# A change to a kernel

A Trainium2 kernel in raw Bass. Each change is traced through the code before it is run; then its result is given, and at the end why.

## The inputs

From the reference program:

~~~python
kernel_name = 'mk_xattn_seq_d2_seqx_r8_70f1e6'
~~~

The reference program's inputs, by name, type and shape:

~~~text
x: float32 [32, 64, 256]
ctx_2048: float32 [32, 64, 256]
mask_BxS2_ik0: int32 [32, 64]
L0_xattn_q_w: float32 [256, 256]
L0_xattn_q_b: float32 [256]
L0_xattn_kv_w: float32 [256, 512]
L0_xattn_kv_b: float32 [512]
L0_xattn_out_w: float32 [256, 256]
L0_xattn_out_b: float32 [256]
L0_xattn_postnorm_w: float32 [256]
L0_xattn_mlp_w1: float32 [256, 1024]
L0_xattn_mlp_b1: float32 [1024]
L0_xattn_mlp_w2: float32 [1024, 256]
L0_xattn_mlp_b2: float32 [256]
L1_xattn_gamma: float32 [64]
L1_xattn_beta: float32 [64]
L1_xattn_Wq: float32 [512, 64]
L1_xattn_bq: float32 [512]
L1_xattn_Wkv: float32 [1024, 64]
L1_xattn_bkv: float32 [1024]
L1_xattn_Wo: float32 [64, 512]
L1_xattn_bo: float32 [64]
~~~

## The kernel

This version passes the check below. Parts that the changes do not touch are left out, as marked.

~~~python
from contextlib import ExitStack
import concourse.bass as bass
from concourse import mybir
F32 = mybir.dt.float32
F32R = mybir.dt.float32r
BF16 = mybir.dt.bfloat16
I32 = mybir.dt.int32
ALU = mybir.AluOpType
ACT = mybir.ActivationFunctionType
AX = mybir.AxisListType
NB = 32
GB = 4
NG = NB // GB
# ... lines 14 to 19 stand in the diff
SMW = 823
class Engine:
    def __init__(self, sem):
        self.sem = sem
        self.n = 0
        self.todo = []
        self.seen = {}
    def do(self, emit, *after, inc=True):
        waits = []
        for t in after:
            if t is None:
                continue
            sem, v = t
            if self.seen.get(id(sem), 0) < v:
                self.seen[id(sem)] = v
                waits.append((sem, v))
        if inc:
            self.n += 1
        self.todo.append((waits, emit, self.sem if inc else None, 1))
        return (self.sem, self.n)
    def dma(self, emit, sem, count, *after):
        self.do(emit, *after, inc=False)
        waits, emit, _, _ = self.todo[-1]
        self.todo[-1] = (waits, emit, sem, 16)
        return (sem, 16 * count)
    def play(self, eng):
        for waits, emit, sem, k in self.todo:
            for s, v in waits:
                eng.wait_ge(s, v)
            if emit is None:
                continue
            ins = emit(eng)
            if sem is not None:
                ins.then_inc(sem, k)
def build(nc, hT, xn_d, ctx_d, msk_d, qw_d, kvw_d, ow_d, w1_d, w2_d, l1_d, sm_d, out_d):
    with ExitStack() as es:
        def sb(name, shape, dt=F32):
            return es.enter_context(nc.sbuf_tensor(name, shape, dt))
        def sem(name):
            return es.enter_context(nc.semaphore(name))
        bank = [es.enter_context(nc.psum_tensor(f"bank{i}", [128, 512], F32)) for i in range(8)]
        PE, VE, SC, PO, SY = (Engine(sem(n)) for n in ("s_pe", "s_ve", "s_sc", "s_po", "s_sy"))
        small = sb("small", [128, SMW])
        def sm(name):
            a, n = SM[name]
            return small[:, a:a + n]
# ... lines 66 to 70 left out
        w2 = [sb(f"w2{i}", [128, 8, 256], F32R) for i in range(2)]
        MM = [sb(f"MM{i}", [128, 512], F32R) for i in range(2)]
        WS = sb("WS", [128, 512], F32R)
        uu = sb("uu", [128, 8])
        cbias = sb("cbias", [128, 1])
        obt = sb("obt", [128, 256])
        mski = sb("mski", [1, GB, 64], I32)
        mrow = [sb(f"mrow{i}", [128, GB, 128], BF16) for i in range(2)]
        onesb = sb("onesb", [128, 128], BF16)
        hraw = sb("hraw", [128, 2, GB, 128])
        hh = [sb(f"hh{i}", [128, 2, GB, 128], F32R) for i in range(2)]
        xnat = sb("xnat", [128, 2, 256])
        xo = sb("xo", [128, 2, 256])
        kT = sb("kT", [128, 2, GB, 128])
        qT = sb("qT", [128, 2, GB, 64])
        vv = sb("vv", [128, GB, 256])
        QDb = sb("QDb", [128, 2, 2, 8, 64])
        QD = [QDb[:, i] for i in range(2)]
        E0 = [sb(f"E0{i}", [128, 8, 128]) for i in range(2)]
        PT0 = sb("PT0", [128, 8, 128])
        nm0 = [sb(f"nm0{i}", [128, 8]) for i in range(2)]
        sum0 = [sb(f"sum0{i}", [128, 8]) for i in range(2)]
        rs0 = [sb(f"rs0{i}", [128, 8]) for i in range(2)]
        tmpo = [sb(f"tmpo{i}", [128, 2, 64]) for i in range(2)]
        AO = sb("AO", [128, 2, GB, 64])
        aos = [sb(f"aos{i}", [128, 2, GB, 64], F32R) for i in range(2)]
# ... lines 97 to 101 left out
        hm = sb("hm", [128, 8, 256])
        gs = [sb(f"gs{i}", [128, 4, 256], F32R) for i in range(2)]
        X1 = [sb(f"X1{i}", [128, 256]) for i in range(4)]
        craw = sb("craw", [128, GB, 256])
        CH = [sb(f"CH{i}", [128, GB, 256], F32R) for i in range(2)]
        CL = [sb(f"CL{i}", [128, GB, 256], F32R) for i in range(2)]
# ... lines 108 to 116 left out
        xnb = sb("xnb", [128, 2, 256])
        xnrm = [xnb[:, i] for i in range(2)]
        XS = [sb(f"XS{i}", [128, 256], F32R) for i in range(2)]
        QS = [sb(f"QS{i}", [128, 8, 256], F32R) for i in range(2)]
        VW = [sb(f"VW{i}", [128, 2, 512]) for i in range(2)]
        E1b = sb("E1b", [128, 4, 2, 256])
        E1 = [E1b[:, i] for i in range(4)]
        nm1 = [sb(f"nm1{i}", [128, 2]) for i in range(4)]
        sum1 = [sb(f"sum1{i}", [128, 2]) for i in range(4)]
        rs1 = [sb(f"rs1{i}", [128, 2]) for i in range(4)]
        PT1b = sb("PT1b", [128, 3, 2, 256])
        PT1 = [PT1b[:, i] for i in range(3)]
        sto = xnb[:, :, :]
        stk, stq = PT1b[:, 0:2], PT1b[:, 2]
        stw1 = hm[:, :, :].rearrange("p k n -> p (k n)").rearrange("p (k n) -> p k n", k=2)
# ... lines 132 to 152 stand in the diff
        def three(out, a, b, start, stop, *after, inc=False):
            mm(out, a[0], b[0], start, False, *after)
            mm(out, a[0], b[1], False, False)
            return mm(out, a[1], b[0], False, stop, inc=inc)
        def f(ap):
            return ap.bitcast(F32)
        d_sm, d_q, d_kv, d_o, d_w1, d_w2, d_l1, d_mk = (sem(n) for n in
                                                        ("d_sm", "d_q", "d_kv", "d_o", "d_w1", "d_w2", "d_l1", "d_mk"))
        d_h, d_x, d_c, d_out = sem("d_h"), sem("d_x"), sem("d_c"), [sem("d_out0"), sem("d_out1")]
        t_small = SY.dma(lambda e: e.dma_start(small[:, :], sm_d), d_sm, 1)
        free_hraw, free_x, free_craw = (), (), ()
        loads = {}
        def load_group(g, after_h=(), after_x=(), after_c=()):
            th = SY.dma(lambda e: e.dma_start(hraw[:, :, :, :], hT[g].rearrange("p (k b t) -> p k b t", k=2, b=GB)),
                        d_h, g + 1, *after_h)
            tx = SY.dma(lambda e: e.dma_start(xnat[:, :, :], xn_d[g].rearrange("(u p) s -> p u s", p=128)),
                        d_x, g + 1, *after_x)
            src = ctx_d[g * GB:(g + 1) * GB].rearrange("b c s -> c b s")
            SY.dma(lambda e: e.dma_start(craw[0:64, :, :], src), d_c, 2 * g + 1, *after_c)
            tc = SY.dma(lambda e: e.dma_start(craw[64:128, :, :], src), d_c, 2 * g + 2)
            tk_ = SY.dma(lambda e: e.dma_start(mski[:, :, :], msk_d[:, g * GB:(g + 1) * GB, :]), d_mk, g + 1)
            loads[g] = (th, tx, tc, tk_)
# ... lines 175 to 177 left out
        t_qw = SY.dma(lambda e: e.dma_start(stq[:, :, :], qw_d.rearrange("(k p) n -> p k n", p=128)), d_q, 1)
        t_ow = SY.dma(lambda e: e.dma_start(sto[:, :, :], ow_d.rearrange("(k p) n -> p k n", p=128)), d_o, 1)
        t_w1 = SY.dma(lambda e: e.dma_start(stw1[:, :, :], w1_d.rearrange("(k p) n -> p k n", p=128)), d_w1, 1)
        t_w2 = SY.dma(lambda e: e.dma_start(stage[:, :, :], w2_d.rearrange("(k p) n -> p k n", p=128)), d_w2, 1)
        t_l1 = SY.dma(lambda e: e.dma_start(l1w[:, :, :], l1_d.rearrange("w o n -> o w n")), d_l1, 1)
        def split(hi, lo, src, *after):
            t = VE.do(lambda e: e.tensor_copy(hi, src), *after)
            return VE.do(lambda e: e.tensor_tensor(lo, src, f(hi), ALU.subtract), t)
        t_ones = PO.do(lambda e: e.memset(onesb[:, :], 1.0))
        PO.do(lambda e: e.memset(mrow[0][:, :, :], 0.0))
        t_mz = PO.do(lambda e: e.memset(mrow[1][:, :, :], 0.0))
        t_hh0 = split(hh[0][:, :, :, :], hh[1][:, :, :, :], hraw[:, :, :, :], loads[0][0])
        t_wk = split(wk[0][:, :, :], wk[1][:, :, :], stk[:, 0, :, :], t_kvw)
        t_wv = split(wv[0][:, :, :], wv[1][:, :, :], stk[:, 1, :, :], t_kvw)
        t_wq = split(wq[0][:, :, :], wq[1][:, :, :], stq[:, :, :], t_qw)
# ... lines 193 to 204 stand in the diff
                        t_w1, t_small) for k in range(2)]
            ready["w1"] = split(w1[0][:, :, :], w1[1][:, :, :], stw1[:, :, :], *ts)
            ready["w2"] = split(w2[0][:, :, :], w2[1][:, :, :], stage[:, :, :], t_w2)
            yield
            W = l1w[:, :, :].rearrange("o w (h c) -> o w h c", h=8)
            def both(b, col, n, lhsT, rhs, start, stop, *after, inc=False):
# ... lines 211 to 224 stand in the diff
            for h in range(8):
                tU = both(bU, 8, 1, W[:, 3, h, :], bv[0:64, h:h + 1], False, h == 7, inc=h == 7)
# ... lines 227 to 243 stand in the diff
        def layer0(g):
            th, tx, tc, tkm = loads[g]
            t_mrow = VE.do(lambda e: e.tensor_scalar(mrow[g % 2][0:1, :, 0:64], mski[:, :, :], 0.0, NEG, ALU.is_equal,
                                                     ALU.mult), tkm, t_mz, qd_free[(GB - 1) % 2])
            if g == 0:
                thh = st["hh"]
            else:
                thh = split(hh[0][:, :, :, :], hh[1][:, :, :, :], hraw[:, :, :, :], th, *st["hh_free"])
# ... lines 252 to 293 stand in the diff
                [128, 2, 256]), ALU.add), tx, ready["obt"], *st["xo_free"])
            t_xb = PO.do(lambda e: e.tensor_tensor(xnat[:, :, :], xnat[:, :, :], sm("b2").unsqueeze(1).to_broadcast(
# ... lines 296 to 396 stand in the diff
                    ysq[:, :], yy[:, u, :], yy[:, u, :], 1.0 / 256, 0.0, ALU.mult, ALU.add, ss[:, u:u + 1]), t)
                t = tt
            t = VE.do(lambda e: e.tensor_scalar(rr[:, :], ss[:, :], 1e-6, None, ALU.add), t)
            t = PO.do(lambda e: e.tensor_tensor(rr[:, :], rr[:, :], sm("mh"), ALU.pow), t)
            yield
            for u in range(2):
# ... lines 403 to 456 stand in the diff
                                                         ALU.subtract), t1, *c_free[cs])
            yield
            if g + 1 < NG:
                load_group(g + 1, (thh,), (x1_ready[2 * g + 1],), (c_ready[g], t_mrow))
            yield
        xn_ready, qs_ready, vw_ready = {}, {}, {}
        xnrm_free, xs_free, qs_free, vw_free = [(), ()], [(), ()], [(), ()], [(), ()]
        def norm_pair(p):
# ... lines 465 to 481 stand in the diff
            t = VE.do(lambda e: e.tensor_tensor(mb[:, :], mu[:, :], aa[:, :], ALU.mult), t)
            t = VE.do(lambda e: e.tensor_tensor(bb[:, :], sm("beta"), mb[:, :], ALU.subtract), t)
            xn_ready[p] = VE.do(lambda e: e.tensor_scalar(xnrm[p % 2][:, :], x[:, :], aa[:, 0:1], bb[:, 0:1],
                                                          ALU.mult, ALU.add), t, *xnrm_free[p % 2])
            yield
        def prep(n):
            p, o, s, g, bg = n // 2, 64 * (n % 2), n % 2, n // GB, n % GB
            if n % 2 == 0:
# ... lines 490 to 542 stand in the diff
                t = mm(pb[:, i * 256:(i + 1) * 256], a, CL[g % 2][:, bg, :], False, True, inc=i == 1)
            if h == 7:
# ... lines 545 to 557 stand in the diff
            t = VE.do(lambda e: e.reciprocal(rs1[r][:, :], sum1[r][:, :]), hs["e", t_])
# ... lines 559 to 578 stand in the diff
            r3, s, c = t_ % 3, n % 2, 64 * (h % 2)
            o = OB[c:c + 64, s * 256:(s + 1) * 256]
            for j in range(2):
                t = mm(o, VW[s][:, j, h * 64:(h + 1) * 64], PT1[r3][:, j, :], h < 2 and j == 0, h >= 6 and j == 1,
                       hs["t", t_], vw_ready[n][j], o_free[0], inc=j == 1)
            pt1_free[r3] = t
            if h == 7:
                vw_free[s] = (t,)
                hs["v", n] = t
        def finish(n):
            p, a, s = n // 2, 64 * (n % 2), n % 2
            x = X1[p % 4]
            o = OB[:, s * 256:(s + 1) * 256]
            t = VE.do(lambda e: e.scalar_tensor_tensor(y1[p % 2][a:a + 64, :], o[a:a + 64, :], cbias[a:a + 64, 0:1],
                                                       x[a:a + 64, :], ALU.add, ALU.add), hs["v", n], yo_free[p % 2],
                      ready["u"])
            z = 64 - a
            t = VE.do(lambda e: e.tensor_tensor(y1[p % 2][a:a + 64, :], o[z:z + 64, :], y1[p % 2][a:a + 64, :],
                                                ALU.add), t, None)
            o_free[0] = t
            if s == 1:
# ... lines 600 to 643 stand in the diff
        def _(e):
            SY.play(e)
        @block.tensor
        def _(e):
            PE.play(e)
        @block.vector
        def _(e):
            VE.play(e)
        @block.scalar
        def _(e):
            SC.play(e)
        @block.gpsimd
        def _(e):
            PO.play(e)
def kernel(x, ctx_2048, mask_BxS2_ik0, L0_xattn_q_w, L0_xattn_q_b, L0_xattn_kv_w, L0_xattn_kv_b, L0_xattn_out_w,
# ... lines 659 to 667 left out
    h = np.concatenate([ctx, x], axis=1).reshape(NG, GB, 128, 2, 128)
    hT = asc(h.transpose(0, 4, 3, 1, 2)).reshape(NG, 128, 2 * GB * 128)
# ... lines 670 to 674 left out
    l1 = asc(np.stack([heads(L1_xattn_Wq), heads(wkv[0]), heads(wkv[1]), heads(np.asarray(L1_xattn_Wo).T)]))
# ... lines 676 to 679 left out
    put("qb", np.asarray(L0_xattn_q_b).reshape(2, 128).T)
    put("kb", kvb[:, 0].reshape(2, 128).T)
    put("vb", kvb[:, 1].reshape(2, 128).T)
    put("b1", np.asarray(L0_xattn_mlp_b1).reshape(8, 128).T)
    put("pw", np.asarray(L0_xattn_postnorm_w).reshape(2, 128).T)
# ... lines 685 to 690 left out
    put("bq", twice(np.asarray(L1_xattn_bq).reshape(8, 64).T))
    bkv = np.asarray(L1_xattn_bkv).reshape(2, 8, 64)
    put("bk", twice(bkv[0].T))
    put("bv", twice(bkv[1].T))
    p = np.arange(128)
    put("par", ((p[:, None] // 16) % 2 == np.arange(2)[None, :]).astype(np.float32))
    put("hm", (p[:, None] // 16 == np.arange(8)[None, :]).astype(np.float32))
# ... lines 698 to 701 left out
    put("avg", np.where(p[:, None] // 64 == p[None, :] // 64, np.float32(1 / 64), np.float32(0)))
    arrays = {
        "hT": hT, "xn": asc(x.reshape(NG, 256, 256)), "ctx": asc(ctx),
        "msk": asc(np.asarray(mask_BxS2_ik0)).reshape(1, NB, 64), "qw": asc(L0_xattn_q_w), "kvw": kvw,
        "ow": asc(L0_xattn_out_w), "w1": asc(L0_xattn_mlp_w1), "w2": asc(L0_xattn_mlp_w2), "l1": l1, "sm": small,
# ... lines 707 to 710 left out
    out = nc.dram_tensor("out_0", (NB, 64, 256), F32, kind="ExternalOutput").ap()
# ... lines 712 to 714 left out
~~~

## The check

Each version is built for the chip and then run in the instruction-level simulator with its race detector on. The run must end, and the outputs must be finite and agree with the reference within bounds. A version can fail by a data race, a semaphore race, a deadlock, NaN or inf, wrong values, a read of memory that it has not written, or a refusal by the build. The simulator fills memory that was never written with NaN and refuses most reads of bytes that still belong to an earlier tile.

## Change 1, to the kernel above

~~~diff
--- before.py
+++ after.py
@@ -14,6 +14,8 @@
 NH0 = 16
 NH1 = 8
 NEG = -1.0e30
+CFG = (105, 34, 2, 3, 4, 5, 6)
+PH = 1
 SM = dict(qb=(0, 2), kb=(2, 2), vb=(4, 2), b1=(6, 8), pw=(14, 2), gamma=(16, 1), beta=(17, 1),
           bo=(18, 1), bq=(19, 8), bk=(27, 8), bv=(35, 8), par=(43, 2), hm=(45, 8), ob=(53, 256), b2=(309, 256),
           ident=(565, 128), avg=(693, 128), mh=(821, 2))
@@ -132,21 +134,16 @@
         stage = QDb[:, :, :, :, :].rearrange("p a b c d -> p (a b c d)").rearrange("p (k n) -> p k n", k=8)
         l1w = E1b[0:64, :, :, :].rearrange("p w a n -> p w (a n)")
         y1 = [sb(f"y1{i}", [128, 256]) for i in range(2)]
-        class Ring:
+        class Banks:
             def __init__(self, banks):
-                self.banks = banks
-                self.free = [() for _ in banks]
-                self.i = 0
+                self.idle = [(b, ()) for b in banks]
             def take(self):
-                for _ in self.banks:
-                    k = self.i % len(self.banks)
-                    self.i += 1
-                    if self.free[k] is not None:
-                        break
-                fr, self.free[k] = self.free[k], None
-                return k, self.banks[k], fr
-        RS, RT, RG = Ring([bank[0], bank[1]]), Ring([bank[2], bank[3]]), Ring([bank[5], bank[6], bank[7]])
-        OB = bank[4]
+                b, after = self.idle.pop(0)
+                return b, after
+            def give(self, b, *after):
+                self.idle.append((b, after))
+        BK = Banks(bank[0:7])
+        OB = bank[7]
         def mm(out, lhsT, rhs, start, stop, *after, inc=False):
             return PE.do(lambda e: e.matmul(out, lhsT, rhs, start=start, stop=stop, skip_group_check=True), *after,
                          inc=inc)
@@ -193,12 +190,12 @@
         ready = {}
         def weights_late():
             ready["wo"] = split(wo[0][:, :, :], wo[1][:, :, :], sto[:, :, :], t_ow)
-            k, b, fr = RG.take()
+            b, fr = BK.take()
             vb = sm("vb")
             mm(b[:, 0:256], vb[:, 0:1].to_broadcast([128, 128]), sto[:, 0, :], True, False, t_ow, t_small, *fr)
             t = mm(b[:, 0:256], vb[:, 1:2].to_broadcast([128, 128]), sto[:, 1, :], False, True, inc=True)
             ready["obt"] = VE.do(lambda e: e.tensor_tensor(obt[:, :], b[:, 0:256], sm("ob"), ALU.add), t)
-            RG.free[k] = (ready["obt"],)
+            BK.give(b, ready["obt"])
             yield
             pw = sm("pw")
             ts = [VE.do(lambda e, k=k: e.tensor_scalar(stw1[:, k, :], stw1[:, k, :], pw[:, k:k + 1], None, ALU.mult),
@@ -211,14 +208,14 @@
                 for a in range(0, 128, 64):
                     t = mm(b[a:a + 64, col:col + n], lhsT, rhs, start, stop, *after, inc=inc and a == 64)
                 return t
-            k1, bM, f1 = RG.take()
+            bM, f1 = BK.take()
             for h in range(8):
                 tM = both(bM, h * 64, 64, W[:, 0, h, :], W[:, 1, h, :], h == 0, h == 7,
                         t_l1, *f1, inc=h == 7)
-            k2, bV, f2 = RG.take()
+            bV, f2 = BK.take()
             for h in range(8):
                 tV = both(bV, h * 64, 64, W[:, 2, h, :], W[:, 3, h, :], h == 0, h == 7, *f2, inc=h == 7)
-            k3, bU, f3 = RG.take()
+            bU, f3 = BK.take()
             bq, bv = sm("bq"), sm("bv")
             for h in range(8):
                 both(bU, h, 1, W[:, 1, h, :], bq[0:64, h:h + 1], h == 0, h == 7, t_small, *f3)
@@ -227,17 +224,18 @@
             t = VE.do(lambda e: e.tensor_scalar(MM[0][:, :], bM[:, :], 0.125, None, ALU.mult), tM)
             ready["M"] = VE.do(lambda e: e.scalar_tensor_tensor(MM[1][:, :], bM[:, :], 0.125, f(MM[0][:, :]),
                                                                 ALU.mult, ALU.subtract), t)
-            RG.free[k1] = (ready["M"],)
+            BK.give(bM, ready["M"])
             t1 = VE.do(lambda e: e.tensor_copy(WS[:, :], bV[:, :]), tV)
             ready["V"] = VE.do(lambda e: e.tensor_tensor(WS[64:128, :], bV[64:128, :], f(WS[64:128, :]),
                                                          ALU.subtract), t1)
-            RG.free[k2] = (ready["V"],)
+            BK.give(bV, ready["V"])
             VE.do(lambda e: e.tensor_scalar(uu[:, :], bU[:, 0:8], 0.125, None, ALU.mult), tU)
             ready["u"] = VE.do(lambda e: e.tensor_tensor(cbias[:, :], bU[:, 8:9], sm("bo"), ALU.add))
-            RG.free[k3] = (ready["u"],)
+            BK.give(bU, ready["u"])
             yield
         st = dict(hh=t_hh0, hh_free=(), kT_free=(), qT_free=(), vv_free=(), ao_free=(), aos_free=(), xo_free=(),
-                  yn_free=(), ynT_free=(), gs_free=(), hm_free=(), gl_free=())
+                  yn_free=(), ynT_free=(), hm_free=(), gl_free=())
+        st["gs_free", 0] = st["gs_free", 1] = None
         qd_free, e0_free, pt0_free = [None, None], [None, None], [None, None]
         x1_ready, x1_free = {}, [(), (), (), ()]
         c_ready, c_free = {}, [(), ()]
@@ -252,42 +250,46 @@
             t_xo = None
             tk = []
             for m in range(2):
-                k, b, fr = RG.take()
+                b, fr = BK.take()
                 for kt in range(2):
                     a = [w[:, kt, m * 128:(m + 1) * 128] for w in wk]
                     t = three(b[:, :], a, [x[:, kt, :, :] for x in hh], kt == 0, kt == 1, thh, t_wk, *fr, inc=kt == 1)
+                yield
                 kb = sm("kb")
                 tk.append(SC.do(lambda e, m=m, b=b: e.activation(kT[:, m, :, :], b[:, :].rearrange(
                     "p (b t) -> p b t", b=GB), ACT.Identity, bias=kb[:, m:m + 1], scale=1.0), t, t_small,
                     *st["kT_free"]))
-                RG.free[k] = (tk[-1],)
-                yield
-            k, b, fr = RG.take()
+                BK.give(b, tk[-1])
+                yield
+            b, fr = BK.take()
             for m in range(2):
                 for kt in range(2):
                     a = [w[:, kt, m * 128:(m + 1) * 128] for w in wq]
                     t = three(b[:, m * 256:(m + 1) * 256], a, [x[:, kt, :, 64:128] for x in hh],
                               m == 0 and kt == 0, kt == 1, t_wq, *fr, inc=kt == 1)
+            yield
             for m in range(2):
                 qb = sm("qb")
                 tq = VE.do(lambda e, m=m, b=b: e.tensor_scalar(
                     qT[:, m, :, :], b[:, m * 256:(m + 1) * 256].rearrange("p (b t) -> p b t", b=GB),
                     qb[:, m:m + 1], 0.0625, ALU.add, ALU.mult), t, t_small, *st["qT_free"])
-            RG.free[k] = (tq,)
+            BK.give(b, tq)
             yield
             tv = []
             for u in range(2):
-                k, b, fr = RG.take()
+                b, fr = BK.take()
                 for i in range(2):
                     for kt in range(2):
                         a = [x[:, kt, 2 * u + i, :] for x in hh]
                         t = three(b[:, i * 256:(i + 1) * 256], a, [w[:, kt, :] for w in wv],
                                   i == 0 and kt == 0, kt == 1, t_wv, *fr, inc=i == 1 and kt == 1)
+                tlast = t
+                yield
                 tv.append(SC.do(lambda e, u=u, b=b: e.copy(
                     vv[:, 2 * u:2 * u + 2, :], b[:, :].rearrange("p (b n) -> p b n", b=2)), t, *st["vv_free"]))
-                RG.free[k] = (tv[-1],)
-                yield
-            st["hh_free"] = (t,)
+                BK.give(b, tv[-1])
+                yield
+            st["hh_free"] = (tlast,)
             if g == 0:
                 yield from weights_late()
             t_xo = PO.do(lambda e: e.tensor_tensor(xo[:, :, :], xnat[:, :, :], obt[:, :].unsqueeze(1).to_broadcast(
@@ -296,101 +298,111 @@
                 [128, 2, 256]), ALU.add), t_xo)
             yield
             tAO, keep = [], {}
-            def at_q(b):
+            def at_q(b, m):
                 r = b % 2
-                for m in range(2):
-                    t = PO.do(lambda e, m=m: e.tensor_tensor(
-                        QD[r][:, m, :, :], qT[:, m, b, :].unsqueeze(1).to_broadcast([128, 8, 64]),
-                        sm("hm").unsqueeze(2).to_broadcast([128, 8, 64]), ALU.mult), tq, qd_free[r], ready["w2"])
-                keep["qd", b] = t
-            def at_s(b, m):
+                keep["qd", b] = PO.do(lambda e: e.tensor_tensor(
+                    QD[r][:, m, :, :], qT[:, m, b, :].unsqueeze(1).to_broadcast([128, 8, 64]),
+                    sm("hm").unsqueeze(2).to_broadcast([128, 8, 64]), ALU.mult), tq, qd_free[r], ready["w2"])
+            def s_mm(b, m):
                 r = b % 2
-                if True:
-                    k, pb, fr = RG.take()
-                    mm(pb[:, :], onesb[:, :], mrow[g % 2][:, b, :].unsqueeze(1).to_broadcast([128, 4, 128]), True, False,
-                       t_mrow, t_ones, keep["qd", b], tk[m], *fr)
-                    for j in range(4):
-                        t = mm(pb[:, j * 128:(j + 1) * 128], QD[r][:, m, 2 * j:2 * j + 2, :], kT[:, m, b, :],
-                               False, j == 3, inc=j == 3)
-                    if m == 1:
-                        qd_free[r] = t
-                    t = VE.do(lambda e, m=m, pb=pb: e.tensor_reduce(
-                        nm0[r][:, 4 * m:4 * m + 4], pb[:, :].rearrange("p (j t) -> p j t", j=4), AX.X, ALU.max,
-                        negate=True), t, e0_free[r])
-                    for j in range(4):
-                        jj = 4 * m + j
-                        t2 = SC.do(lambda e, j=j, jj=jj, pb=pb: e.activation(
-                            E0[r][:, jj, :], pb[:, j * 128:(j + 1) * 128], ACT.Exp, bias=nm0[r][:, jj:jj + 1],
-                            scale=1.0, accum_out=sum0[r][:, jj:jj + 1]), t, e0_free[r])
-                    RG.free[k] = (t2,)
-                    keep["e", b, m] = t2
-            def at_n(b):
+                pb, fr = BK.take()
+                mm(pb[:, :], onesb[:, :], mrow[g % 2][:, b, :].unsqueeze(1).to_broadcast([128, 4, 128]), True, False,
+                   t_mrow, t_ones, keep["qd", b], tk[m], *fr)
+                for j in range(4):
+                    t = mm(pb[:, j * 128:(j + 1) * 128], QD[r][:, m, 2 * j:2 * j + 2, :], kT[:, m, b, :],
+                           False, j == 3, inc=j == 3)
+                if m == 1:
+                    qd_free[r] = t
+                keep["s", b] = (pb, t)
+            def s_max(b, m):
                 r = b % 2
-                t = VE.do(lambda e: e.reciprocal(rs0[r][:, :], sum0[r][:, :]), keep["e", b, 1])
+                pb, t = keep["s", b]
+                keep["m", b] = VE.do(lambda e: e.tensor_reduce(
+                    nm0[r][:, 4 * m:4 * m + 4], pb[:, :].rearrange("p (j t) -> p j t", j=4), AX.X, ALU.max,
+                    negate=True), t, e0_free[r])
+            def s_exp(b, m):
+                r = b % 2
+                pb, t = keep["s", b]
+                for j in range(4):
+                    jj = 4 * m + j
+                    t2 = SC.do(lambda e, j=j, jj=jj: e.activation(
+                        E0[r][:, jj, :], pb[:, j * 128:(j + 1) * 128], ACT.Exp, bias=nm0[r][:, jj:jj + 1],
+                        scale=1.0, accum_out=sum0[r][:, jj:jj + 1]), keep["m", b], e0_free[r])
+                BK.give(pb, t2)
+                keep["e", b] = t2
+            def at_n(b, m):
+                r, c = b % 2, slice(4 * m, 4 * m + 4)
+                t = VE.do(lambda e: e.reciprocal(rs0[r][:, c], sum0[r][:, c]), keep["e", b])
                 keep["n", b] = PO.do(lambda e: e.tensor_tensor(
-                    E0[r][:, :, :], E0[r][:, :, :], rs0[r][:, :].unsqueeze(2).to_broadcast([128, 8, 128]),
+                    E0[r][:, c, :], E0[r][:, c, :], rs0[r][:, c].unsqueeze(2).to_broadcast([128, 4, 128]),
                     ALU.mult), t)
-            def at_t(b, m):
+            def t_mm(b, m):
                 r = b % 2
-                k, pb, fr = RG.take()
+                pb, fr = BK.take()
                 for j in range(4):
                     t = PE.do(lambda e, j=j: e.transpose(pb[:, j * 128:(j + 1) * 128], E0[r][:, 4 * m + j, :],
                                                          sm("ident")), keep["n", b], *fr, inc=j == 3)
                 if m == 1:
                     e0_free[r] = t
+                keep["tp", b] = (pb, t)
+            def t_ev(b, m):
+                pb, t = keep["tp", b]
                 tt = SC.do(lambda e: e.copy(PT0[:, 4 * m:4 * m + 4, :], pb[:, :].rearrange(
                     "p (j t) -> p j t", j=4)), t, pt0_free[0])
-                RG.free[k] = (tt,)
-                keep["t", b, m] = tt
-            def at_v(b):
-                r = b % 2
-                k, pb, fr = RG.take()
+                BK.give(pb, tt)
+                keep["t", b] = tt
+            def v_mm(b):
+                pb, fr = BK.take()
                 for m in range(2):
                     for j in range(4):
                         t = mm(pb[32 * j:32 * j + 32, m * 128:(m + 1) * 128],
                                vv[:, b, 128 * m + 32 * j:128 * m + 32 * j + 32], PT0[:, 4 * m + j, :],
-                               m == 0, m == 1, tv[b // 2], keep["t", b, 1], *fr, inc=m == 1 and j == 3)
+                               m == 0, m == 1, tv[b // 2], keep["t", b], *fr, inc=m == 1 and j == 3)
                 pt0_free[0] = t
+                keep["o", b] = (pb, t)
+            def v_ev(b, which):
+                r = b % 2
+                pb, t = keep["o", b]
                 o = pb[:, 0:256].rearrange("p (m h q) -> p m h q", m=2, h=2)
                 par = sm("par")
-                t2 = SC.do(lambda e: e.activation(tmpo[r][:, :, :], o[:, :, 0, :], ACT.Copy, bias=0.0,
-                                                  scale=par[:, 0:1]), t, keep.get(("ao", b - 2)))
+                if which == 0:
+                    keep["o2", b] = SC.do(lambda e: e.activation(tmpo[r][:, :, :], o[:, :, 0, :], ACT.Copy, bias=0.0,
+                                                                 scale=par[:, 0:1]), t, keep.get(("ao", b - 2)))
+                    return
                 t3 = VE.do(lambda e: e.scalar_tensor_tensor(AO[:, :, b, :], o[:, :, 1, :], par[:, 1:2],
-                                                            tmpo[r][:, :, :], ALU.mult, ALU.add), t2, *st["ao_free"])
-                RG.free[k] = (t3,)
+                                                            tmpo[r][:, :, :], ALU.mult, ALU.add), keep["o2", b],
+                           *st["ao_free"])
+                BK.give(pb, t3)
                 keep["ao", b] = t3
-            for i in range(GB + 3):
-                if i < GB:
-                    at_q(i)
-                if 0 <= i - 2 < GB:
-                    at_n(i - 2)
-                yield
-                for m in range(2):
-                    if 0 <= i - 1 < GB:
-                        at_s(i - 1, m)
-                        yield
-                if 0 <= i - 2 < GB:
-                    for m in range(2):
-                        at_t(i - 2, m)
-                    yield
-                    at_v(i - 2)
-                    yield
+            micro = {0: lambda b: at_q(b, 0), 1: lambda b: at_q(b, 1), 4: lambda b: s_mm(b, 0),
+                     5: lambda b: s_max(b, 0), 6: lambda b: s_exp(b, 0), 7: lambda b: (at_n(b, 0), s_mm(b, 1)),
+                     8: lambda b: s_max(b, 1), 9: lambda b: s_exp(b, 1), 10: lambda b: at_n(b, 1),
+                     12: lambda b: t_mm(b, 0), 13: lambda b: t_ev(b, 0), 14: lambda b: t_mm(b, 1),
+                     15: lambda b: t_ev(b, 1), 16: lambda b: v_mm(b), 17: lambda b: v_ev(b, 0),
+                     18: lambda b: v_ev(b, 1)}
+            OFF = 9
+            for i in range(OFF * (GB - 1) + max(micro) + 1):
+                for b in range(GB):
+                    if i - OFF * b in micro:
+                        micro[i - OFF * b](b)
+                yield
             st["qT_free"] = (keep["qd", GB - 1],)
             st["kT_free"] = (qd_free[(GB - 1) % 2],)
             st["vv_free"] = (pt0_free[0],)
             t = split(aos[0][:, :, :, :], aos[1][:, :, :, :], AO[:, :, :, :], keep["ao", GB - 1], *st["aos_free"])
             st["ao_free"] = (t,)
             yield
-            k, pb, fr = RG.take()
+            pb, fr = BK.take()
             for u in range(2):
                 for kt in range(2):
                     a = [x[:, kt, 2 * u:2 * u + 2, :] for x in aos]
                     t1 = three(pb[:, u * 256:(u + 1) * 256], a, [w[:, kt, :] for w in wo], u == 0 and kt == 0,
                                kt == 1, t, ready["wo"], *fr, inc=u == 1 and kt == 1)
             st["aos_free"] = (t1,)
+            yield
             t = VE.do(lambda e, pb=pb: e.tensor_tensor(yy[:, :, :], pb[:, :].rearrange("p (u n) -> p u n", u=2), xo[:, :, :],
                                                 ALU.add), t1, t_xo)
-            RG.free[k] = (t,)
+            BK.give(pb, t)
             st["xo_free"] = (t,)
             for u in range(2):
                 tt = VE.do(lambda e, u=u: e.tensor_tensor_reduce(
@@ -403,54 +415,64 @@
                 tn = VE.do(lambda e, u=u: e.tensor_scalar(yy[:, u, :], yy[:, u, :], rr[:, u:u + 1], None, ALU.mult),
                            t, *st["yn_free"])
             yield
-            k, pb, fr = RG.take()
+            pb, fr = BK.take()
             for kt in range(2):
                 for u in range(2):
                     t = PE.do(lambda e, kt=kt, u=u, pb=pb: e.transpose(pb[:, kt * 256 + u * 128:kt * 256 + u * 128 + 128],
                                                                 yy[:, u, kt * 128:(kt + 1) * 128], sm("ident")),
                               tn, *fr, inc=kt == 1 and u == 1)
             st["yn_free"] = (t,)
+            yield
             src = pb[:, :].rearrange("p (k t) -> p k t", k=2)
             t1 = SC.do(lambda e: e.copy(ynT[0][:, :, :], src), t, *st["ynT_free"])
             tT = VE.do(lambda e: e.tensor_tensor(ynT[1][:, :, :], src, f(ynT[0][:, :, :]), ALU.subtract), t1)
-            RG.free[k] = (tT,)
+            BK.give(pb, tT)
             yield
             b1 = sm("b1")
             for c in range(4):
-                k, pb, fr = RG.take()
+                pb, fr = BK.take()
                 for i in range(2):
                     m = 2 * c + i
                     for kt in range(2):
                         a = [w[:, kt, m * 128:(m + 1) * 128] for w in w1]
                         t = three(pb[:, i * 256:(i + 1) * 256], a, [x[:, kt, :] for x in ynT], i == 0 and kt == 0,
                                   kt == 1, tT, ready["w1"], *fr, inc=i == 1 and kt == 1)
+                st["ynT_free"] = (t,)
+                yield
                 th_ = VE.do(lambda e, c=c, pb=pb: e.tensor_tensor(
                     hm[:, 2 * c:2 * c + 2, :], pb[:, :].rearrange("p (i t) -> p i t", i=2),
                     b1[:, 2 * c:2 * c + 2].unsqueeze(2).to_broadcast([128, 2, 256]), ALU.add), t, *st["hm_free"])
-                RG.free[k] = (th_,)
-                yield
-            st["ynT_free"] = (t,)
+                BK.give(pb, th_)
+                yield
             tg = SC.do(lambda e: e.activation(hm[:, :, :], hm[:, :, :], ACT.Gelu_apprx_tanh), th_, *st["gl_free"])
             yield
-            k, pb, fr = RG.take()
-            for c in range(2):
-                t = VE.do(lambda e, c=c: e.tensor_copy(gs[0][:, :, :], hm[:, 4 * c:4 * c + 4, :]), tg, *st["gs_free"])
-                tgs = PO.do(lambda e, c=c: e.tensor_tensor(gs[1][:, :, :], hm[:, 4 * c:4 * c + 4, :],
-                                                           f(gs[0][:, :, :]), ALU.subtract), t)
-                yield
-                for u in range(2):
-                    for kt in range(4 * c, 4 * c + 4):
-                        a = [x[:, kt % 4, u * 128:(u + 1) * 128] for x in gs]
-                        t = three(pb[:, u * 256:(u + 1) * 256], a, [w[:, kt, :] for w in w2],
-                                  kt == 0 and u == 0, kt == 7, tgs, ready["w2"], *fr, inc=kt % 4 == 3)
-                st["gs_free"] = (t,)
-                yield
+            pb, fr = BK.take()
+            gs_ready = {}
+            for c in range(6):
+                if c < 4:
+                    z = slice(2 * (c % 2), 2 * (c % 2) + 2)
+                    t = VE.do(lambda e, c=c, z=z: e.tensor_copy(gs[0][:, z, :], hm[:, 2 * c:2 * c + 2, :]), tg,
+                              st["gs_free", c % 2])
+                    gs_ready[c] = PO.do(lambda e, c=c, z=z: e.tensor_tensor(
+                        gs[1][:, z, :], hm[:, 2 * c:2 * c + 2, :], f(gs[0][:, z, :]), ALU.subtract), t)
+                    yield
+                if c >= 2:
+                    d = c - 2
+                    for u in range(2):
+                        for kt in range(2 * d, 2 * d + 2):
+                            a = [x[:, kt % 4, u * 128:(u + 1) * 128] for x in gs]
+                            t = three(pb[:, u * 256:(u + 1) * 256], a, [w[:, kt, :] for w in w2], kt == 0 and u == 0,
+                                      kt == 7, gs_ready[d], ready["w2"], *fr, inc=kt % 2 == 1)
+                    st["gs_free", d % 2] = t
+                    yield
+            tgs = gs_ready[3]
+            yield
             st["hm_free"] = (tgs,)
             for u in range(2):
                 p = 2 * g + u
                 x1_ready[p] = VE.do(lambda e, u=u, p=p: e.tensor_tensor(
                     X1[p % 4][:, :], pb[:, u * 256:(u + 1) * 256], xnat[:, u, :], ALU.add), t, t_xb, *x1_free[p % 4])
-            RG.free[k] = (x1_ready[2 * g + 1],)
+            BK.give(pb, x1_ready[2 * g + 1])
             cs = g % 2
             t1 = VE.do(lambda e: e.tensor_copy(CH[cs][:, :, :], craw[:, :, :]), tc, *c_free[cs])
             c_ready[g] = PO.do(lambda e: e.tensor_tensor(CL[cs][:, :, :], craw[:, :, :], f(CH[cs][:, :, :]),
@@ -465,17 +487,19 @@
             x = X1[p % 4]
             t = VE.do(lambda e: e.bn_stats(st6[:, :], x[:, :]), x1_ready[p])
             tm = VE.do(lambda e: e.bn_aggr(mv[:, :], st6[:, :]), t)
-            k, pb, fr = RG.take()
+            yield
+            pb, fr = BK.take()
             t = mm(pb[:, 0:1], sm("avg"), mv[:, 0:1], True, True, tm, t_small, *fr, inc=True)
             yield
             tmu = VE.do(lambda e: e.tensor_copy(mu[:, :], pb[:, 0:1]), t)
             t = VE.do(lambda e: e.tensor_tensor(dd[:, :], mv[:, 0:1], mu[:, :], ALU.subtract), tmu)
             t = VE.do(lambda e: e.scalar_tensor_tensor(ee[:, :], dd[:, :], dd[:, 0:1], mv[:, 1:2], ALU.mult, ALU.add),
                       t)
+            yield
             t = mm(pb[:, 2:3], sm("avg"), ee[:, :], True, True, t, inc=True)
             yield
             t = VE.do(lambda e: e.tensor_scalar(rstd[:, :], pb[:, 2:3], 1e-5, None, ALU.add), t)
-            RG.free[k] = (t,)
+            BK.give(pb, t)
             t = PO.do(lambda e: e.tensor_tensor(rstd[:, :], rstd[:, :], sm("mh")[:, 0:1], ALU.pow), t)
             yield
             t = VE.do(lambda e: e.tensor_tensor(aa[:, :], rstd[:, :], sm("gamma"), ALU.mult), t)
@@ -490,53 +514,64 @@
                 yield from norm_pair(p)
             q = 64 - o
             xr = xnrm[p % 2]
+            yield
             t = SC.do(lambda e: e.copy(XS[s][o:o + 64, :], xr[o:o + 64, :]), xn_ready[p], *xs_free[s])
+            yield
             txs = VE.do(lambda e: e.tensor_tensor(XS[s][q:q + 64, :], xr[o:o + 64, :], f(XS[s][o:o + 64, :]),
                                                   ALU.subtract), t)
             if n % 2 == 1:
                 xnrm_free[p % 2] = (txs,)
             yield
+            yield
             ch, cl = CH[g % 2], CL[g % 2]
-            tv = []
-            for j in range(2):
-                k, pb, fr = RG.take()
-                mm(pb[:, :], ch[:, bg, j * 128:(j + 1) * 128], WS[:, :], True, False, ready["V"], c_ready[g], *fr)
-                t = mm(pb[:, :], cl[:, bg, j * 128:(j + 1) * 128], WS[:, :], False, True, inc=True)
-                E = (SC, VE)[j]
-                tv.append(E.do((lambda e, pb=pb: e.copy(VW[s][:, 0, :], pb[:, :])) if j == 0 else
-                               (lambda e, pb=pb: e.tensor_copy(VW[s][:, 1, :], pb[:, :])), t, *vw_free[s]))
-                RG.free[k] = (tv[-1],)
-            vw_ready[n] = tv
-            yield
             for c in range(2):
-                k, pb, fr = RG.take()
+                pb, fr = BK.take()
                 for i in range(2):
                     pr = 2 * c + i
                     sl = pb[:, i * 256:(i + 1) * 256]
                     mm(sl, MM[0][:, pr * 128:(pr + 1) * 128], XS[s][:, :], i == 0, False, txs, ready["M"],
                        ready["u"], *fr)
                     t = mm(sl, MM[1][:, pr * 128:(pr + 1) * 128], XS[s][:, :], False, True, inc=i == 1)
+                tlast = t
+                yield
+                yield
                 where = [(4 * c + j, 64 * (j % 2), pb[64 * (j % 2):64 * (j % 2) + 64, 256 * (j // 2):256 * (j // 2) + 256])
                          for j in range(4)]
-                for h, a, sl in where:
-                    th = SC.do(lambda e, h=h, a=a, sl=sl: e.activation(
-                        QS[s][a:a + 64, h, :], sl, ACT.Identity, bias=uu[a:a + 64, h:h + 1], scale=1.0),
-                        t, *qs_free[s])
-                for h, a, sl in where:
-                    z = 64 - a
-                    tl = VE.do(lambda e, h=h, a=a, z=z, sl=sl: e.scalar_tensor_tensor(
-                        QS[s][z:z + 64, h, :], sl, uu[a:a + 64, h:h + 1], f(QS[s][a:a + 64, h, :]), ALU.add,
-                        ALU.subtract), th, *qs_free[s])
-                    qs_ready[n, h] = tl
-                RG.free[k] = (tl,)
-                yield
-            xs_free[s] = (t,)
+                for d in range(2):
+                    for h, a, sl in where[2 * d:2 * d + 2]:
+                        th = SC.do(lambda e, h=h, a=a, sl=sl: e.activation(
+                            QS[s][a:a + 64, h, :], sl, ACT.Identity, bias=uu[a:a + 64, h:h + 1], scale=1.0),
+                            t, *qs_free[s])
+                    yield
+                for d in range(2):
+                    for h, a, sl in where[2 * d:2 * d + 2]:
+                        z = 64 - a
+                        tl = VE.do(lambda e, h=h, a=a, z=z, sl=sl: e.scalar_tensor_tensor(
+                            QS[s][z:z + 64, h, :], sl, uu[a:a + 64, h:h + 1], f(QS[s][a:a + 64, h, :]), ALU.add,
+                            ALU.subtract), th, *qs_free[s])
+                        qs_ready[n, h] = tl
+                    yield
+                BK.give(pb, tl)
+                yield
+            xs_free[s] = (tlast,)
+            tv = []
+            for j in range(2):
+                pb, fr = BK.take()
+                mm(pb[:, :], ch[:, bg, j * 128:(j + 1) * 128], WS[:, :], True, False, ready["V"], c_ready[g], *fr)
+                t = mm(pb[:, :], cl[:, bg, j * 128:(j + 1) * 128], WS[:, :], False, True, inc=True)
+                yield
+                E = (SC, VE)[j]
+                tv.append(E.do((lambda e, pb=pb: e.copy(VW[s][:, 0, :], pb[:, :])) if j == 0 else
+                               (lambda e, pb=pb: e.tensor_copy(VW[s][:, 1, :], pb[:, :])), t, *vw_free[s]))
+                BK.give(pb, tv[-1])
+            vw_ready[n] = tv
+            yield
         e1_free, pt1_free, hs = [None] * 4, [None] * 3, {}
         o_free, y1_free, yo_free = [None, None], [None, None], [None, None]
         def stage_s(t_):
             n, h = divmod(t_, 8)
             s, g, bg, r = n % 2, n // GB, n % GB, t_ % 4
-            k, pb, fr = RS.take()
+            pb, fr = BK.take()
             for i in range(2):
                 a = QS[s][:, h, i * 128:(i + 1) * 128]
                 mm(pb[:, i * 256:(i + 1) * 256], a, CH[g % 2][:, bg, :], i == 0, False, qs_ready[n, h], *fr)
@@ -545,13 +580,20 @@
                 qs_free[s] = (t,)
                 if bg == GB - 1:
                     hs["c", g] = t
-            t = VE.do(lambda e: e.tensor_reduce(nm1[r][:, :], pb[:, :].rearrange("p (i t) -> p i t", i=2), AX.X,
+            hs["s", t_] = (pb, t)
+        def stage_x(t_):
+            r = t_ % 4
+            pb, t = hs["s", t_]
+            hs["m", t_] = VE.do(lambda e: e.tensor_reduce(nm1[r][:, :], pb[:, :].rearrange("p (i t) -> p i t", i=2), AX.X,
                                                 ALU.max, negate=True), t, e1_free[r])
+        def stage_e(t_):
+            r = t_ % 4
+            pb, t = hs["s", t_]
             for i in range(2):
                 t2 = SC.do(lambda e, i=i: e.activation(E1[r][:, i, :], pb[:, i * 256:(i + 1) * 256], ACT.Exp,
                                                        bias=nm1[r][:, i:i + 1], scale=1.0,
-                                                       accum_out=sum1[r][:, i:i + 1]), t, e1_free[r])
-            RS.free[k] = (t2,)
+                                                       accum_out=sum1[r][:, i:i + 1]), hs["m", t_], e1_free[r])
+            BK.give(pb, t2)
             hs["e", t_] = t2
         def stage_n(t_):
             r = t_ % 4
@@ -559,20 +601,24 @@
             hs["n", t_] = PO.do(lambda e: e.tensor_tensor(
                 E1[r][:, :, :], E1[r][:, :, :], rs1[r][:, :].unsqueeze(2).to_broadcast([128, 2, 256]), ALU.mult), t)
         def stage_t(t_):
-            r, r3 = t_ % 4, t_ % 3
-            k, pb, fr = RT.take()
+            r = t_ % 4
+            pb, fr = BK.take()
             for j in range(2):
                 for i in range(2):
                     t = PE.do(lambda e, i=i, j=j: e.transpose(
                         pb[:, j * 256 + i * 128:j * 256 + i * 128 + 128], E1[r][:, i, j * 128:(j + 1) * 128],
                         sm("ident")), hs["n", t_], *fr, inc=i == 1 and j == 1)
             e1_free[r] = t
+            hs["tp", t_] = (pb, t)
+        def stage_u(t_):
+            r3 = t_ % 3
+            pb, t = hs["tp", t_]
             src = pb[:, :].rearrange("p (j t) -> p j t", j=2)
             if t_ % 4 == 3:
                 t2 = SC.do(lambda e: e.copy(PT1[r3][:, :, :], src), t, pt1_free[r3])
             else:
                 t2 = VE.do(lambda e: e.tensor_copy(PT1[r3][:, :, :], src), t, pt1_free[r3])
-            RT.free[k] = (t2,)
+            BK.give(pb, t2)
             hs["t", t_] = t2
         def stage_v(t_):
             n, h = divmod(t_, 8)
@@ -600,44 +646,51 @@
                 x1_free[p % 4] = (t,)
                 yo_free[p % 2] = SY.dma(lambda e: e.dma_start(out_d[2 * p:2 * p + 2].rearrange("b c s -> (b c) s"),
                                                               y1[p % 2][:, :]), d_out[p % 2], p // 2 + 1, t)
+        CH0, CH1, LE, LN, LT, LU, LV = CFG
+        left0, left1 = [], []
+        cnt=0
         for _ in layer0(0):
-            pass
+            cnt+=1
         for _ in prep(0):
             pass
-        bg0, bg1 = None, None
         T = NB * 8
-        n0 = 0
-        for t_ in range(T + 3):
+        stages = [(0, stage_s), (1, stage_x), (LE, stage_e), (LN, stage_n), (LT, stage_t), (LU, stage_u), (LV, stage_v)]
+        bg0, bg1, n0, done0, done1 = None, None, 100, 0, 0
+        for t_ in range(T + LV):
             n, h = divmod(t_, 8)
-            if t_ < T:
-                if h == 0 and n % GB == 0 and n // GB + 1 < NG:
+            if t_ < T and h == 0 and n % GB == 0:
+                if n // GB + 1 < NG:
                     if n // GB >= 1:
                         c_free[(n // GB + 1) % 2] = (hs["c", n // GB - 1],)
-                    bg0 = layer0(n // GB + 1)
-                stage_s(t_)
-            if 0 <= t_ - 1 < T:
-                stage_n(t_ - 1)
-            if bg0 is not None:
-                for _ in range(2):
-                    next(bg0, None)
-                if h == 7 and n % GB == GB - 2:
+                    bg0, done0 = layer0(n // GB + 1), 0
+            if t_ < T and h == 7 and n + 1 < NB:
+                pass
+            for i, (lag, step) in enumerate(stages):
+                if 0 <= t_ - lag < T:
+                    step(t_ - lag)
+                    if step is stage_v and (t_ - lag) % 8 == 7:
+                        finish((t_ - lag) // 8)
+                if bg0 is not None:
+                    at = 7 * (8 * (n % GB) + h) + i
+                    while done0 < CH0 * (at + 1) / 168:
+                        done0 += 1
+                        next(bg0, None)
+                if bg1 is not None and t_ < T:
+                    while done1 < CH1 * (7 * h + i - 7) / 42:
+                        done1 += 1
+                        next(bg1, None)
+                if step is stage_v and t_ < T and n + 1 < NB and h == 0:
+                    bg1, done1 = prep(n + 1), 0
+            if t_ < T and h == 7:
+                if bg1 is not None:
+                    for _ in bg1:
+                        left1.append(1)
+                    bg1 = None
+                if bg0 is not None and n % GB == GB - 2:
                     for _ in bg0:
-                        pass
+                        left0.append(1)
                     bg0 = None
-            if 0 <= t_ - 2 < T:
-                stage_t(t_ - 2)
-            if 0 <= t_ - 3 < T:
-                stage_v(t_ - 3)
-                if (t_ - 3) % 8 == 7:
-                    finish((t_ - 3) // 8)
-            if t_ < T and n + 1 < NB:
-                if h == 0:
-                    bg1 = prep(n + 1)
-                if h >= 1:
-                    next(bg1, None)
-                if h == 7:
-                    for _ in bg1:
-                        pass
+        print('LEFT', len(left0), len(left1), cnt)
         SY.do(None, (d_out[0], 16 * (NB // 4)), (d_out[1], 16 * (NB // 4)), inc=False)
         block = es.enter_context(nc.Block())
         @block.sync
~~~

### Trace

1. The hunks, in order.
   - `CFG`, `PH` are added.
   - `Ring` becomes `Banks`: a FIFO over bank[0:7], with `OB = bank[7]`.
   - `weights_late` moves to take/give.
   - `gs_free` is split into two keys.
   - Layer 0 gets yields between PE work and evacuation.
   - Layer-0 attention becomes a `micro` table with offset 9 (QD, E0, PT0, nm0, sum0, tmpo, AO).
   - The MLP uses gs in halves.
   - `norm_pair` and `prep` get more yields, and the VW block moves behind the QS block.
   - Layer 1 becomes seven stages with lags 0,1,2,3,4,5,6 (E1, nm1, PT1, VW).
   - The driver paces the two generators with `CH0=105`, `CH1=34`.

2. Can the new code deadlock? `do` waits only on tokens of instructions already appended. Appending order is therefore a topological order of every queue and wait. No cycle can form.

3. Can `self.idle.pop(0)` meet an empty list? In layer 1, stage_s holds t, t-1 and t-2 until stage_e: 3 banks, then 2. Stage_t adds one to the one that stage_u returns: 1, then 2. Layer 1 thus holds at most 4. `prep` gives before each take: 1. In the micro loop, image b holds a bank in slots 4-6, 7-9, 12-13, 14-15 and 16-18, and b+1 is shifted by 9. At i=13 `t_ev` gives before `s_mm` takes. At i=14 two are held, at i=16 two. The maximum is 4+1+2 = 7, exactly the pool. `weights_late` takes three while layer 0 runs alone. The list does not run empty.

4. Micro loop buffers. QD[r]: `s_mm(b,1)` at 7 sets `qd_free[r]`, and `at_q(b+2,0)` runs at 18. E0/nm0/sum0: `t_mm(b,1)` at 14 sets `e0_free[r]`, and `s_max(b+2,0)` runs at 23. PT0: `v_mm(b)` at 16 sets `pt0_free[0]`, and `t_ev(b+1,0)` runs at 22. tmpo: `v_ev(b-2,1)` falls at relative slot 0 of b, before slot 17. Each free token exists when it is read. `keep["s", b]` is replaced at slot 7, after `s_exp(b,0)` at 6 used it.

5. MLP halves: chunk c writes z = 0:2 or 2:4, and `gs_free[c%2]` is set by d=c-2 after c's own copy. For c=2 the copy reads `st["gs_free", 0]`, while d=0's matmuls are emitted later in the same trip. Is that a stale token? The copy of c=2 into gs[0][:,0:2] comes before the matmuls of d=0 that read kt%4=0,1. Step through: c=0 copy, c=1 copy, c=2 copy (slots 0:2 again), then the d=0 matmuls. These read slots that c=2 has already overwritten. They wait `gs_ready[0]`, a PO token earlier than c=2's. In group 0 `gs_free[0]` is None, so nothing orders c=2's VE copy into gs[0][:,0:2] against the PE reads of d=0. In a later group the token comes from the previous group's d=2, and does not cover them either. This is a fault: a chunk is overwritten before its reader is emitted.

6. Is that count right? `for c in range(6)`: `if c < 4` copies chunk c, `if c >= 2` multiplies d = c-2. z repeats with period 2, so chunk 2 shares z with chunk 0. Copies 0, 1, 2 precede multiply 0. Copy 2 waits on `tg`, already met. The PE wait for `gs_ready[0]` is met after one PO subtraction, so VE writes hi slots 0:2 and PO writes lo slots 0:2 while PE may be reading them. Depending on timing the values are chunk 2's or chunk 0's; in either case the access is unordered. The w2 matmul `a = [x[:, kt % 4, ...] for x in gs]` with kt=0 confirms the slot.

7. Can another PE wait bring order? The d=0 matmuls also wait `*fr`, the release of a bank taken before the copies, and `ready["w2"]`; both are older than copy 2. In `layer0(0)` nothing else interleaves. The race stands in group 0.

8. E1, nm1, PT1. Iteration T runs stage_x(T-1), and its predecessor T-5 was transposed in iteration T-1. Stage_u(T-5) writes PT1[(T-5)%3], and stage_v(T-8) ran in iteration T-2. Both close.

9. VW moved late in `prep`: `tv.append(E.do(..., t, *vw_free[s]))`. While tile n runs, `prep(n+1)` writes VW[(n+1)%2], last read by tile n-1. Its final stage_v is emitted at iteration 8(n-1)+7+6 = 8n+5, slot i=6, and only that sets `vw_free[s]`. Yields of `prep`: norm_pair 6, then 4, then 7 per c, i.e. 14, then 3. That is 21 for an odd tile and 27 for an even one. The VW[0] write is in call 20 (odd) or 26 (even).

10. Pacing is `done1 < 34 * (7h+i-7)/42`. Call 26 needs 7h+i-7 = 31, i.e. h=5, i=3; call 27 needs 33, h=5, i=5. Both precede h=5, i=6. Call 20 needs 24, h=4, i=3. For n=1, prep(2) reads `vw_free[0] == ()`. SC writes VW[0][:,0] with only the matmul token, while PE's stage_v(7) comes later and waits `hs["t",7]`, issued on SC at iteration 12, before that write. The read is unordered with the write unless a recycled bank happens to link them, and in either case may see tile 2's values. This is a second fault of the same kind.

11. The remaining places. OB keeps its `o_free[0]` wait. QS[s] was last read by stage_s h=7 of tile n-1, before `prep(n+1)` exists. `print` has no effect on the device.

12. Weighing: the gs reuse occurs in every group, the first included, and the VW reuse from tile 1 onwards. Both also threaten values, but the race detector should meet two unordered accesses to the same SBUF bytes first. The forecast is a data race, with wrong values as the alternative.

Verdict before the run: it fails with a data race (chance of passing: 3 in 100).

### Result

The version failed with a data race.

~~~text
RaceCondition: Single-core race (core 0)
WRITE(gs0) without proper synchronization with prior op WRITE(gs0) which is DVE instruction #62, but this WRITE is only synchronized with DVE instructions through #61.
Prior Instruction I-6687 : DVE TensorCopy wait:S[s_sc]>=50 out=[dt.float32r@gs0_set:[[1024, 128], [1, 512]]] in=[dt.float32@hm_set:[[2048, 128], [1, 512]]]  update:S[s_ve]++1
Current Instruction I-6689 : DVE TensorCopy out=[dt.float32r@gs0_set:[[1024, 128], [1, 512]]] in=[dt.float32@hm_set+1024:[[2048, 128], [1, 512]]]  update:S[s_ve]++1
~~~

## Trying a fix

Step 5 found it: I-6687 (DVE #62) is chunk 0's copy, I-6689 (`hm_set+1024`) chunk 2's, both on `gs0` elements 0:512, ordered only through #61. Multiply d must precede copy d+2. Steps 9 and 10 find the same slip on `VW`; pacing must follow the last `stage_v`.

~~~diff
--- before.py
+++ after.py
@@ -15,5 +15,5 @@
 NH1 = 8
 NEG = -1.0e30
-CFG = (105, 34, 2, 3, 4, 5, 6)
+CFG = (105, 24, 2, 3, 4, 5, 6)
 PH = 1
 SM = dict(qb=(0, 2), kb=(2, 2), vb=(4, 2), b1=(6, 8), pw=(14, 2), gamma=(16, 1), beta=(17, 1),
@@ -450,11 +450,4 @@
             gs_ready = {}
             for c in range(6):
-                if c < 4:
-                    z = slice(2 * (c % 2), 2 * (c % 2) + 2)
-                    t = VE.do(lambda e, c=c, z=z: e.tensor_copy(gs[0][:, z, :], hm[:, 2 * c:2 * c + 2, :]), tg,
-                              st["gs_free", c % 2])
-                    gs_ready[c] = PO.do(lambda e, c=c, z=z: e.tensor_tensor(
-                        gs[1][:, z, :], hm[:, 2 * c:2 * c + 2, :], f(gs[0][:, z, :]), ALU.subtract), t)
-                    yield
                 if c >= 2:
                     d = c - 2
@@ -465,4 +458,11 @@
                                       kt == 7, gs_ready[d], ready["w2"], *fr, inc=kt % 2 == 1)
                     st["gs_free", d % 2] = t
+                    yield
+                if c < 4:
+                    z = slice(2 * (c % 2), 2 * (c % 2) + 2)
+                    t = VE.do(lambda e, c=c, z=z: e.tensor_copy(gs[0][:, z, :], hm[:, 2 * c:2 * c + 2, :]), tg,
+                              st["gs_free", c % 2])
+                    gs_ready[c] = PO.do(lambda e, c=c, z=z: e.tensor_tensor(
+                        gs[1][:, z, :], hm[:, 2 * c:2 * c + 2, :], f(gs[0][:, z, :]), ALU.subtract), t)
                     yield
             tgs = gs_ready[3]
~~~

Copy 2 now waits for multiply 0, which waited for copy 0 through `gs_ready[0]`; later chunks and groups chain likewise. With `CH1` at 24, call 20 needs 7h+i-7 of at least 34, which is h=5, i=6, just after `vw_free` is set; call 26 needs 44. Yield counts and the bound of seven banks stay. The margin at call 20 is one slot, and a further unordered pair hidden until now is the main risk. Chance of passing: 84 in 100.

The patched version passed the check.

The pass, simulator only and not on a chip, confirms the new order of the `gs` loop and the new `CH1` together; `CH1` = 24 is not proven alone. The patch cures the fault by emitting readers first. It gives up copy 2's lead over multiply 0 and the earlier pacing of `prep`. "pacing must follow the last `stage_v`" is too strong: only the `VW` writes must. A guard before that block in `prep` would be sturdier than a rate.

## Why change 1 failed

A slot's next fill must be ordered after the last readers of its previous fill, by their token or by one that comes after them; the message asks for an order even between two writes of one engine. Before the change the next copy waited on `*st["gs_free"]`, set after each chunk's matmuls.

A chip would be harmed too: chunk 2 can overwrite slots that Pool's subtraction and the d = 0 matmuls still have to read, and no semaphore holds it back.

The trace in hindsight. The forecast of a data race was right. Steps 5 and 6 decided it, and they hold. They argued from the PE reads; the checker met the copy-copy pair on DVE first, which the trace did not name.

The counts behind the `VW` fault hold on recount: 21 and 27 yields, calls 20 and 26 at 24 and 31, and the last `stage_v` at 8n+5. No run met that fault by itself, because the `gs` race stopped the first version and the patched version closes both. At `CH1` = 24 the two calls fall at 34 and 44, after `vw_free` is set, call 20 in the first slot that is safe.

The runs bear out the conclusion of step 3. Every `self.idle.pop(0)` runs in Python during emission, and both versions reached the simulator, so the list never ran empty. The figure of 7 itself is not tested.

To carry over. When emission of a double-buffered chunk is moved ahead of its consumer, number the fills and the reads in emission order, and check that the free token read by fill c was set by the readers of fill c-2, or is ordered after them, rather than left at None or at an older round's value.
